# A change to a kernel

A Trainium2 kernel in raw Bass. Each change is traced through the code before it is run; then its result is given, and at the end why.

## The inputs

The reference program's inputs, by name, type and shape:

~~~text
x: float32 [8, 64, 512]
ctx_1024: float32 [8, 1601, 512]
mask_SxS2_ik0: int32 [64, 1601]
L0_xattn_Wq: float32 [512, 512]
L0_xattn_Wk: float32 [512, 512]
L0_xattn_Wv: float32 [512, 512]
L0_xattn_gru_wih: float32 [1536, 512]
L0_xattn_gru_whh: float32 [1536, 512]
L0_xattn_gru_bih: float32 [1536]
L0_xattn_gru_bhh: float32 [1536]
L0_xattn_slot_norm_w: float32 [512]
L0_xattn_input_norm_w: float32 [512]
L0_attn_ln_w: float32 [512]
L0_attn_ln_b: float32 [512]
L0_attn_A_log: float32 [512, 16]
L0_attn_B_mat: float32 [512, 16]
L0_attn_C_mat: float32 [512, 16]
L0_attn_D_vec: float32 [512]
L0_attn_out_w: float32 [512, 512]
L0_attn_out_b: float32 [512]
L0_attn_ln2_w: float32 [512]
L0_attn_ln2_b: float32 [512]
L0_attn_ffn1_w: float32 [2048, 512]
L0_attn_ffn1_b: float32 [2048]
L0_attn_ffn2_w: float32 [512, 2048]
L0_attn_ffn2_b: float32 [512]
L0_ffn_conv_w: float32 [512, 512, 3]
L0_ffn_conv_b: float32 [512]
L0_ffn_wqkv: float32 [1536, 512]
L0_ffn_bqkv: float32 [1536]
L0_ffn_wo: float32 [512, 512]
L0_ffn_bo: float32 [512]
L0_ffn_ln1_g: float32 [512]
L0_ffn_ln1_b: float32 [512]
L0_ffn_gate_w: float32 [512, 8]
L0_ffn_gate_b: float32 [8]
L0_ffn_w1: float32 [8, 512, 2048]
L0_ffn_b1: float32 [8, 2048]
L0_ffn_w2: float32 [8, 2048, 512]
L0_ffn_b2: float32 [8, 512]
L0_ffn_ln2_g: float32 [512]
L0_ffn_ln2_b: float32 [512]
L1_xattn_Wq: float32 [512, 512]
L1_xattn_bq: float32 [512]
L1_xattn_Wk: float32 [512, 512]
L1_xattn_bk: float32 [512]
L1_xattn_Wv: float32 [512, 512]
L1_xattn_bv: float32 [512]
L1_xattn_Wo: float32 [512, 512]
L1_xattn_bo: float32 [512]
L1_attn_Wq: float32 [512, 512]
L1_attn_bq: float32 [512]
L1_attn_Wk: float32 [512, 512]
L1_attn_bk: float32 [512]
L1_attn_Wv: float32 [512, 512]
L1_attn_bv: float32 [512]
L1_attn_Wo: float32 [512, 512]
L1_attn_bo: float32 [512]
L1_ffn_router_w: float32 [512, 8]
L1_ffn_w1: float32 [8, 512, 2048]
L1_ffn_w2: float32 [8, 2048, 512]
~~~

## The kernel

This version passes the check below. Parts that the changes do not touch are left out, as marked.

~~~python
import numpy as np
import concourse.bass as bass
from concourse import mybir
from contextlib import ExitStack, contextmanager
FP32, BF16, I32 = mybir.dt.float32, mybir.dt.bfloat16, mybir.dt.int32
FP32R = mybir.dt.float32r
ALU, ACT, AX = mybir.AluOpType, mybir.ActivationFunctionType, mybir.AxisListType
B, S, D = 8, 64, 512
T = B * S
P = 128
KC = D // P
M = 1601
# ... lines 13 to 30 left out
SMALL += ["s4.wq", "s4.wk", "s4.wv", "s4.wo", "s5.wq", "s5.wk", "s5.wv", "s5.wo"]
AT = {n: i for i, n in enumerate(SMALL)}
VECS = [("slot_w", 4), ("in_w", 4), ("bih", 12), ("bhh", 12), ("ln_w", 4), ("ln_b", 4), ("D", 4), ("out_b", 4),
# ... lines 34 to 50 left out
        self.at, self.per = {}, {}
class Steps:
# ... lines 53 to 55 left out
    def load(self, key, name=None, by=16):
        self.count[key] = self.count.get(key, 0) + by
# ... lines 58 to 63 left out
        self.new.at[name] = self.new.at[other] if other else (self.own_key, self.count[self.own_key], self.inside)
    def done(self, name, back=0):
        key, n, loop = self.marks.at.get(name, (self.own_key, 1, None))
        per, reps = self.marks.per.get((loop, key), (0, 1))
        if loop is None:
            return self.sems[key], n
        if loop == self.inside:
            assert n - per * back >= 0, (name, n, per)
            return self.sems[key], n - per * back + self.i * per
        return self.sems[key], n + per * (reps - 1)
    def last(self, *names, back=0):
        last = {}
        for name in names:
            key, n, _ = self.marks.at.get(name, (self.own_key, 1, None))
            if n >= last.get(key, (0, None))[0]:
# ... lines 79 to 81 left out
        self.new.at[name] = (key, self.count[key], loop)
    def own(self):
        n = self.count.get(self.own_key, 0)
        if self.inside is not None:
            n = n + self.i * self.marks.per.get((self.inside, self.own_key), (0, 1))[0]
        return self.sems[self.own_key], n
    @contextmanager
    def loop(self, eng, name, reps):
        before = dict(self.count)
# ... lines 91 to 94 left out
        for key, n in list(self.count.items()):
            per = n - before.get(key, 0)
# ... lines 97 to 104 left out
def build(nc, marks, new, t, stages=(1, 2, 3, 4, 5, 6)):
    ctx = ExitStack()
    with ctx:
# ... lines 108 to 113 left out
        X = sb("X", [P, KC, T])
        TS = [sb(f"T{k}", [P, KC, T]) for k in range(6)]
# ... lines 116 to 161 left out
        PS = ctx.enter_context(nc.psum_tensor("PS", [P, 8, 512], FP32))
# ... lines 163 to 169 left out
        def bank(k, n=512):
# ... lines 171 to 173 left out
        if 1 in stages:
# ... lines 175 to 181 left out
        if 2 in stages:
            order += [(n, AT[n]) for n in ["s2.out"] + [f"s2.ffn{1 if x[0] == 'a' else 2}_{x[1]}" for x in EXPERT]]
        if 3 in stages:
            order += [(n, AT[n]) for n in SMALL if n.startswith("s3.")] + [("s3.moe", None)]
        for st in (4, 5):
            if st in stages:
                order += [(n, AT[n]) for n in SMALL if n.startswith(f"s{st}.")]
        if 6 in stages:
            order += [("s6.moe", None)]
        slot, before, place = {}, {}, 0
        last = [None] * RING
        for name, tile in order:
# ... lines 194 to 200 left out
            else:
                slot[name] = OWN_SLOT.get(name, place % RING)
# ... lines 203 to 205 left out
        before_wk_high = before.get("s4.wo")
        if 4 in stages:
            before["s4.wo"] = "s4.wk"
            if 5 in stages:
                before["s5.wq"] = "s4.wv"
# ... lines 211 to 215 left out
        if 6 in stages and 5 in stages:
            home6 = [(x, f"spare_loaded{k}", "s4.v3.3") for k, x in enumerate([RA4[1], RA4[2], RB4[2], probs6, SQ1[:, :, :]])]
            home6 += [(ring[slot[f"s5.{w}"]][:, :, :], f"weights_loaded{slot[f's5.{w}']}", f"s5.{w}.used") for w in ("wq", "wk", "wv")]
            home6 += [(RA4[0], "spare_loaded5", "s5.at.T3.3"), (ring[slot["s5.wo"]][:, :, :], f"weights_loaded{slot['s5.wo']}", "s5.wo.used")]
# ... lines 220 to 230 left out
        bank_reader = {}
        def linear_pe(pe, at, tag, terms, banks, outs, after=(), chunks=None):
            for due in at.last(*after):
                pe.wait_ge(*due)
            for n, oc in enumerate(outs):
                k = banks[n % len(banks)]
                if bank_reader.get(k):
# ... lines 238 to 254 left out
        def chunk_steps(name, suffix=""):
            return [f"{name}{c}{suffix}" for c in range(KC)]
        NTG = T // P
        MEAN, RSTD, RSTD2 = (rstd[:, k * P:(k + 1) * P] for k in range(3))
        def norm_var(pe, at, tag, squared):
            if bank_reader.get(6):
# ... lines 261 to 274 left out
        def spread(k0):
            return PS[:, k0:k0 + NTG, 3 * P:4 * P]
        def by_group(a):
            return a.rearrange("p (u t) -> p u t", u=NTG)
        def spread_pe(pe, at, done, ready, x, k0):
            pe.wait_ge(*at.done(ready))
            for u in range(NTG):
                r = slice(u * HD, (u + 1) * HD)
                mm = pe.matmul(PS[:, k0 + u, 3 * P:4 * P], C["ident"][r, u * HD:u * HD + 1].broadcast_to([HD, P]), x[r, :], start=True, stop=True)
            mm.then_inc(*at.step(done))
        def norm_mean(pe, at, tag, x, after, k0=0):
            if bank_reader.get(6):
                pe.wait_ge(*at.done(bank_reader[6]))
            token_sums(pe, at, f"{tag}.mean", x, after, slice(0, P))
            for k in range(k0, k0 + NTG):
                if k != 6 and bank_reader.get(k):
                    pe.wait_ge(*at.done(bank_reader[k]))
            spread_pe(pe, at, f"{tag}.mean.all", f"{tag}.mean.out", MEAN, k0)
        def norm_squares(pe, at, tag, squared):
            token_sums(pe, at, f"{tag}.var", squared, [f"{tag}.square.{c}" for c in range(KC)], slice(P, 2 * P))
            bank_reader[6] = f"{tag}.root"
        def norm_scale(pe, at, tag, k0=0):
            spread_pe(pe, at, f"{tag}.scale", f"{tag}.inverse", RSTD2 if tag == "s2.ln1" else RSTD, k0)
            bank_reader.update({k0 + u: f"{tag}.done" for u in range(NTG)})
        constants = sq[:, :, :].rearrange("p a k -> p (a k)").bitcast(BF16)[:, 0:512]
        def turn_over(pe, at, n, k=7):
            pe.wait_ge(*at.done("idb"))
            if bank_reader.get(k):
# ... lines 303 to 314 stand in the diff
            act.activation(RSTD, PS[:, 6, P:2 * P], ACT.Sqrt, bias=v(eps)).then_inc(*at.step(f"{tag}.root"))
        def norm_act(act, at, tag, eps, xc):
            act.activation(unread[:, :], C["ident"][:, 0:1], ACT.Sqrt).then_inc(*at.step())
            for c in range(KC):
                act.wait_ge(*at.done(f"{tag}.centred.{c}"))
                act.activation(TS[5][:, c, :], xc[:, c, :], ACT.Square).then_inc(*at.step(f"{tag}.square.{c}"))
            norm_root(act, at, tag, eps)
        def norm_centre(dve, at, tag, x, xc, k0=0):
            dve.wait_ge(*at.done(f"{tag}.mean"))
            dve.tensor_copy(MEAN, PS[:, 6, 0:P]).then_inc(*at.step(f"{tag}.mean.out"))
            dve.wait_ge(*at.done(f"{tag}.mean.all"))
            for c in range(KC):
                dve.tensor_tensor(by_group(xc[:, c, :]), by_group(x[:, c, :]), spread(k0), ALU.subtract).then_inc(*at.step(f"{tag}.centred.{c}"))
        def norm_inverse(dve, at, tag):
            dve.wait_ge(*at.done(f"{tag}.root"))
            dve.reciprocal(RSTD, RSTD).then_inc(*at.step(f"{tag}.inverse"))
        def norm_apply(dve, at, tag, xc, y, w=None, b=None, k0=0, cs=range(KC)):
            dve.wait_ge(*at.done(f"{tag}.scale"))
            for c in cs:
                if w:
                    op = dve.scalar_tensor_tensor(out=by_group(y[:, c, :]), in0=by_group(xc[:, c, :]), scalar=v(w, c), in1=spread(k0),
                                                    op0=ALU.mult, op1=ALU.mult)
                else:
                    op = dve.tensor_tensor(by_group(y[:, c, :]), by_group(xc[:, c, :]), spread(k0), ALU.mult)
                op.then_inc(*at.step(f"{tag}.done.{c}"))
                if b:
                    dve.wait_ge(*at.own())
                    dve.tensor_scalar(y[:, c, :], y[:, c, :], v(b, c), None, ALU.add).then_inc(*at.step(f"{tag}.done.{c}"))
            at.same(f"{tag}.done")
        def norm_dve(dve, at, tag, x, y, w=None, b=None, xc=None, k0=0):
            norm_centre(dve, at, tag, x, xc, k0)
            norm_inverse(dve, at, tag)
            norm_apply(dve, at, tag, xc, y, w, b, k0)
# ... lines 348 to 452 left out
        def s1_pe(pe, at):
            def merged(j, kcs):
                g = GATES[j]
                for kc in kcs:
                    k = MBANK[j][kc]
                    if bank_reader.get(k):
# ... lines 459 to 469 left out
            def product(oc):
# ... lines 471 to 474 left out
                if bank_reader.get(k):
# ... lines 476 to 480 left out
            norm_mean(pe, at, "s1.ln", X, [], 2)
# ... lines 482 to 485 left out
            norm_scale(pe, at, "s1.ln", 2)
# ... lines 487 to 489 left out
            for it in range(3):
                L = f"s1.{it}"
                def scores(b, h, between=None):
                    if it and b == 0 and h == 0:
                        turn_over(pe, at, 18, 7)
                    if it and b == 1 and h == 1:
                        turn_over(pe, at, 7, 2)
# ... lines 497 to 511 left out
                def transposes(b, h):
# ... lines 513 to 516 left out
                    for k in (4, 5):
                        if bank_reader.get(k):
# ... lines 519 to 523 left out
                def updates(b, h):
                    m0, mt = HALF[h]
                    if it == 0 and h == 0 and b:
                        turn_over(pe, at, (0, 7, 19, 34)[b], 6)
# ... lines 528 to 530 left out
                    if h == 0 and bank_reader.get(6):
# ... lines 532 to 537 left out
                def totals(b, h):
                    m0, mt = HALF[h]
                    if h == 0 and bank_reader.get(7):
# ... lines 541 to 547 left out
                def turn(b):
                    pe.wait_ge(*at.done(f"{L}.un.{b}"))
                    if bank_reader.get(7):
# ... lines 551 to 557 left out
                for oc in range(KC):
                    if bank_reader.get(oc):
# ... lines 560 to 571 left out
                def recurrent(k, between=None):
                    w, tag, banks, first, last = GRU[k]
                    xh, xl, ready = (SLH, SLL, "state") if w[:3] == "whh" else (SNH, SNL, "update")
                    pe.wait_ge(*at.done(f"{L}.{w}.low"))
                    for oc in range(KC):
# ... lines 577 to 580 left out
                        if first and bank_reader.get(banks + oc):
# ... lines 582 to 635 left out
        def s1_act(act, at):
            def product_out(oc):
                act.wait_ge(*at.done(f"s1.G.{oc}"))
                act.activation(wt("s1.0.G")[:, oc, :], bank(PBANK[oc]), ACT.Copy, scale=v("slot_w", oc)).then_inc(*at.step(f"s1.G.{oc}.out"))
            def merged_out(j, kcs):
                g = GATES[j]
                for kc in kcs:
# ... lines 643 to 647 left out
                    act.activation(SPARE[j][kc], bank(MBANK[j][kc]).rearrange("p (c k) -> p c k", c=KC), ACT.Copy,
                                   scale=v("in_w", kc)).then_inc(*at.step(f"s1.m{g}.{kc}.out"))
# ... lines 650 to 652 left out
            def q_out(L, oc):
                act.wait_ge(*at.done(f"{L}.q.{oc}"))
                act.activation(SN[:, oc, :], bank(oc), ACT.Copy, scale=inws[:, oc:oc + 1]).then_inc(*at.step(f"{L}.q.{oc}.out"))
# ... lines 656 to 676 left out
            for it in range(3):
# ... lines 678 to 759 left out
                for c in range(KC):
                    act.activation(SNH[:, c, :], UP[:, c, :], ACT.Copy).then_inc(*at.step(f"{L}.update.high{c}"))
# ... lines 762 to 773 left out
                if it == 2 and 2 in stages:
# ... lines 775 to 779 left out
        CONV_DVE = 2
        CONV_PE = range(CONV_DVE, KC)
        dve_shares = [(c, 0, B) for c in range(CONV_DVE)]
        pe_from = {c: 0 for c in CONV_PE}
# ... lines 784 to 786 left out
        lag_groups = [(c, g) for c in CONV_PE for g in range(S // LAGS)]
# ... lines 788 to 790 left out
        def diagonals_act(act, at, which):
            act.wait_ge(*at.done("s2.response"))
            for n in which:
# ... lines 794 to 796 left out
                for j in range(g * LAGS, (g + 1) * LAGS):
                    act.activation(diag(c, j), C["ident"], ACT.Copy, scale=kconv[:, c, j:j + 1]).then_inc(*at.step(f"s2.diag.{c}.{g}"))
        def response_dve(dve, at):
            dve.wait_ge(*at.done("s2.powers"))
            dve.tensor_reduce(kconv[:, :, :].rearrange("p c j -> p j c"), pw, AX.X, ALU.add).then_inc(*at.step())
# ... lines 802 to 804 left out
        def s1_dve(dve, at):
# ... lines 806 to 809 left out
            norm_dve(dve, at, "s1.ln", X, SL, xc=SN, k0=2)
# ... lines 811 to 833 left out
            for it in range(3):
# ... lines 835 to 845 left out
                def shifted(b, h):
# ... lines 847 to 853 left out
                    dve.tensor_reduce(mx[:, 0:2 * mt], grouped(x), AX.X, ALU.max).then_inc(*at.step())
                    dve.wait_ge(*at.own())
                    dve.tensor_tensor(grouped(x), grouped(x), spread(mx, mt), ALU.subtract).then_inc(*at.step(f"{L}.sub{h}.{b}"))
                def below_maxima(b, h):
# ... lines 858 to 861 left out
                    dve.tensor_reduce(mx[:, 0:2 * mt], raw, AX.X, ALU.max).then_inc(*at.step())
# ... lines 863 to 869 left out
                def weights(b, h):
# ... lines 871 to 873 left out
                    dve.tensor_reduce(sm[:, 0:2 * mt], grouped(x), AX.X, ALU.add).then_inc(*at.step())
# ... lines 875 to 945 left out
                for c in range(KC):
                    dve.wait_ge(*at.done(f"{L}.update.high{c}"))
                    dve.tensor_tensor(SNL[:, c, :], UP[:, c, :], SNH[:, c, :].bitcast(FP32), ALU.subtract).then_inc(*at.step(f"{L}.update.low{c}"))
# ... lines 949 to 960 left out
                if it == 2 and 2 in stages:
                    response_dve(dve, at)
                low(5)
                for c in range(KC):
                    dve.wait_ge(*at.done(f"{L}.n.{c}"))
                    dve.tensor_tensor(RG[:, c, :], SL[:, c, :], UP[:, c, :], ALU.subtract).then_inc(*at.step())
                    if it == 2:
                        dve.tensor_tensor(X[:, c, :], X[:, c, :], UP[:, c, :], ALU.add).then_inc(*at.step())
                for c in range(KC):
# ... lines 970 to 973 left out
                    if it == 2:
                        dve.tensor_tensor(X[:, c, :], X[:, c, :], RG[:, c, :], ALU.add).then_inc(*at.step(f"x1.{c}"))
                    else:
                        dve.tensor_tensor(SL[:, c, :], UP[:, c, :], RG[:, c, :], ALU.add).then_inc(*at.step(f"{L}.sl.{c}"))
                at.same(f"{L}.sl", None if it < 2 else "x1.3")
            at.same("x1")
        def high_at(k):
            return WH[2] if k == 0 else WH[k % 2]
        def expert_pe(pe, at, tag, w, ahead=None, between=None, turned={}):
# ... lines 983 to 995 left out
            def output(s, k):
                pe.wait_ge(*at.done(w(k) + ".low"))
                for oc in range(KC):
                    if s == 0 and bank_reader.get(4 + oc):
# ... lines 1000 to 1017 left out
            bank_reader.update({k: f"{tag}.h3.{k}.out" for k in range(4)})
        def expert_high(act, at, w, k, ahead=None):
# ... lines 1020 to 1029 left out
        def expert_act(act, at, tag, w, func, bias, raw, made, ahead=None, w_ahead=None, between=None):
# ... lines 1031 to 1054 left out
        def expert_dve(dve, at, tag, w, raw, made, between=None):
# ... lines 1056 to 1061 left out
                        dve.wait_ge(*at.done(f"{tag}.h{s}.{oc}.out"))
                        dve.tensor_tensor(HL[s % 2][:, oc, :], raw[:, oc, :], HH[s % 2][:, oc, :].bitcast(FP32),
                                          ALU.subtract).then_inc(*at.step(f"{tag}.h{s}.{oc}.low"))
                if between and k in between:
                    between[k]()
        def split_act(act, at, tag, x, ready, b):
            for c in range(KC):
                act.wait_ge(*at.done(f"{ready}.{c}"))
                act.activation(XH[:, c, :], x[:, c, :], ACT.Identity, bias=v(b, c)).then_inc(*at.step(f"{tag}.high{c}"))
        def split_dve(dve, at, tag, x, b):
            for c in range(KC):
                dve.wait_ge(*at.done(f"{tag}.high{c}"))
                dve.scalar_tensor_tensor(out=XL[:, c, :], in0=x[:, c, :], scalar=v(b, c), in1=XH[:, c, :].bitcast(FP32),
                                         op0=ALU.add, op1=ALU.subtract).then_inc(*at.step(f"{tag}.split"))
        abc = misc[:, 256:448].rearrange("p (a c n) -> p a c n", a=3, c=KC)
        R2, N2, Y2 = TS[0], TS[1], TS[2]
        xn, y = (a[:, :, :].rearrange("p c (b s) -> p c b s", b=B) for a in (N2, Y2))
        def FFN(k):
            return f"s2.ffn{1 if EXPERT[k][0] == 'a' else 2}_{EXPERT[k][1]}"
        def s2_pool(pool, at):
            pool.wait_ge(*at.done("s2.decay"))
            pool.tensor_tensor(pw[:, 0], abc[:, 1], abc[:, 2], ALU.mult).then_inc(*at.step())
            for j in range(1, S):
                pool.wait_ge(*at.own())
# ... lines 1086 to 1102 stand in the diff
                y = bank(c).rearrange("p (b s) -> p b s", b=B)
                for j in range(S):
                    if j % LAGS == 0:
                        pe.wait_ge(*at.done(f"s2.diag.{c}.{j // LAGS}"))
                    mm = pe.matmul(y[:, pe_from[c]:B, j:S], diag(c, j), xn[:, c, pe_from[c]:B, 0:S - j], start=(j == 0), stop=(j == S - 1))
                    if j % LAGS == LAGS - 1:
                        mm.then_inc(*at.step(f"s2.lags.{c}.{j // LAGS}"))
                bank_reader[c] = f"s2.silu.{c}"
            pe.wait_ge(*at.done("s2.out"))
            for n, c in enumerate((2, 3, 0, 1)):
                pe.wait_ge(*at.done(f"s2.silu.{c}"))
                for oc in range(KC):
                    if n == 0 and oc == 3:
                        pe.wait_ge(*at.done("s2.silu.3"))
                    elif n == 0 and bank_reader.get(oc):
                        pe.wait_ge(*at.done(bank_reader[oc]))
                    mm = pe.matmul(bank(oc), wt("s2.out")[:, c, oc * P:(oc + 1) * P], Y2[:, c, :], start=(n == 0), stop=(n == KC - 1))
                    if n == KC - 1:
                        mm.then_inc(*at.step(f"s2.out.{oc}"))
                        bank_reader[oc] = f"s2.out.{oc}.out"
            at.same("s2.out.used")
            norm_pe(pe, at, "s2.ln2", R2, chunk_steps("s2.out.", ".out"), 22)
            for due in at.last("s2.split", *(f"s2.out.{c}.out" for c in range(KC))):
                pe.wait_ge(*due)
            expert_pe(pe, at, "s2.ffn", FFN)
        def s2_act(act, at):
            if 1 not in stages:
                diagonals_act(act, at, range(EARLY))
            norm_act(act, at, "s2.ln", "eps5", R2)
            act.wait_ge(*at.done("s2.ln1.var"))
            act.activation(RSTD2, RSTD2, ACT.Sqrt, bias=v("eps5")).then_inc(*at.step("s2.ln1.root"))
            diagonals_act(act, at, range(EARLY, len(lag_groups)))
            for c in CONV_PE:
                act.wait_ge(*at.done(f"s2.lags.{c}.{S // LAGS - 1}"))
                n = pe_from[c] * S
                act.activation(Y2[:, c, n:T], bank(c)[:, n:T], ACT.Silu).then_inc(*at.step(f"s2.silu.{c}"))
            act.wait_ge(*at.done("s2.conv"))
            for c, b0, b1 in dve_shares:
                act.activation(Y2[:, c, b0 * S:b1 * S], Y2[:, c, b0 * S:b1 * S], ACT.Silu).then_inc(*at.step(f"s2.silu.{c}"))
            at.same("s2.silu")
            expert_high(act, at, FFN, 0)
            norm_act(act, at, "s2.ln2", "eps5", N2)
            split_act(act, at, "s2", N2, "s2.ln2.done", "ln2_b")
            expert_act(act, at, "s2.ffn", FFN, ACT.Gelu, lambda k: v("ffn1_b", k), TS[3], 1)
# ... lines 1147 to 1153 stand in the diff
            dve.wait_ge(*at.own())
            dve.tensor_tensor(RSTD2, RSTD2, PS[:, 6, P:2 * P], ALU.mult).then_inc(*at.step("s2.ln1.var"))
            dve.wait_ge(*at.done("s2.ln1.root"))
# ... lines 1157 to 1163 stand in the diff
            for j in range(1, S):
                for c, b0, b1 in dve_shares:
                    dve.wait_ge(sems["vector_done"], at.count["vector_done"] - len(dve_shares) + 1)
                    dve.scalar_tensor_tensor(out=y[:, c, b0:b1, j:S], in0=xn[:, c, b0:b1, 0:S - j], scalar=kconv[:, c, j:j + 1],
                                                 in1=y[:, c, b0:b1, j:S], op0=ALU.mult, op1=ALU.add).then_inc(*at.step("s2.conv"))
            norm_apply(dve, at, "s2.ln", R2, R2, k0=4)
            for c in range(KC):
                dve.wait_ge(*at.done(f"s2.out.{c}"))
                dve.wait_ge(*at.own())
                dve.scalar_tensor_tensor(out=R2[:, c, :], in0=bank(c), scalar=v("out_b", c), in1=R2[:, c, :],
                                             op0=ALU.add, op1=ALU.add).then_inc(*at.step(f"s2.out.{c}.out"))
            at.same("s2.res", "s2.out.3.out")
            dve.wait_ge(*at.own())
            norm_dve(dve, at, "s2.ln2", R2, N2, w="ln2_w", xc=N2)
            split_dve(dve, at, "s2", N2, "ln2_b")
            for c in range(KC):
                dve.tensor_tensor(X[:, c, :], X[:, c, :], R2[:, c, :], ALU.add).then_inc(*at.step())
            expert_dve(dve, at, "s2.ffn", FFN, TS[3], 1)
            for c in range(KC):
                dve.wait_ge(*at.done(f"s2.ffn.y{c}"))
                dve.wait_ge(*at.own())
                dve.scalar_tensor_tensor(out=X[:, c, :], in0=bank(4 + c), scalar=v("ffn2_b", c), in1=X[:, c, :],
                                             op0=ALU.add, op1=ALU.add).then_inc(*at.step(f"s2.ffn.y{c}.out"))
            at.same("x2", "s2.ffn.y3.out")
# ... lines 1188 to 1197 left out
        def scores_pe(pe, at, tag, Q, K, bp):
            if bp:
                pe.wait_ge(*at.done(f"{tag}.raw{bp - 1}"))
            else:
                for k in range(G):
                    if bank_reader.get(k):
# ... lines 1204 to 1211 left out
            if bp == NBP - 1:
                bank_reader.update({k: f"{tag}.raw{bp}" for k in range(G)})
        def values_of(pe, at, tag, V, bp):
            for g in range(KC):
# ... lines 1216 to 1218 left out
                if bank_reader.get(k):
# ... lines 1220 to 1224 left out
            if bank_reader.get(7):
# ... lines 1226 to 1234 left out
        def attn_act(act, at, tag):
            def exps(bp):
                act.wait_ge(*at.done(f"{tag}.sub{bp}"))
                act.activation(raw5[bp % 2], raw5[bp % 2], ACT.Exp, scale=HD ** -0.5).then_inc(*at.step(f"{tag}.exp{bp}"))
# ... lines 1239 to 1248 left out
        def attn_dve(dve, at, tag, O, mask, values):
            def maxima(bp):
# ... lines 1251 to 1255 left out
                if mask:
# ... lines 1257 to 1259 left out
                    dve.tensor_reduce(m, x, AX.X, ALU.max).then_inc(*at.step())
# ... lines 1261 to 1263 left out
                dve.tensor_reduce(m.rearrange("p (a g) -> p a g", a=G), ps, AX.X, ALU.max).then_inc(*at.step())
# ... lines 1265 to 1268 left out
            def normalise(bp):
                x, sm = raw5[bp % 2], sums[bp % 2]
                dve.wait_ge(*at.done(f"{tag}.exp{bp}"))
                dve.tensor_reduce(sm, x, AX.X, ALU.add).then_inc(*at.step())
# ... lines 1273 to 1296 left out
        def values_pe(pe, at, tag, w, x, banks, tts=range(T // P)):
            for tt in tts:
                k = banks[tt % len(banks)]
                if bank_reader.get(k):
# ... lines 1301 to 1309 left out
        def values_dve(dve, at, tag, V, bias, banks, tts=range(T // P)):
# ... lines 1311 to 1327 left out
        def gate_pe(pe, at, tag, x, w, ready, k):
            if bank_reader.get(k):
# ... lines 1330 to 1348 left out
        def gate_dve(dve, at, tag, bias, k):
# ... lines 1350 to 1353 left out
            dve.tensor_reduce(gst[:, 0:4], ga, AX.X, ALU.max).then_inc(*at.step())
# ... lines 1355 to 1357 left out
            dve.tensor_reduce(gst[:, 4:8], ga, AX.X, ALU.add).then_inc(*at.step())
# ... lines 1359 to 1370 left out
        def linear3_pe(pe, at, tag, w, banks):
            pe.wait_ge(*at.done(w + ".low"))
            for oc in range(KC):
                if bank_reader.get(banks[oc]):
                    pe.wait_ge(*at.done(bank_reader[banks[oc]]))
                for c in range(KC):
                    if oc == 0:
                        pe.wait_ge(*at.done(f"s3.x3.low{c}"))
# ... lines 1379 to 1382 left out
        def s3_pool(pool, at):
            low_part(pool, at, "s3.conv0", TAPH[0])
            low_part(pool, at, "s3.conv1", TAPH[1])
            if 2 in stages:
# ... lines 1387 to 1401 left out
        def s3_pe(pe, at):
            norm_mean(pe, at, "s3.ln", X, chunk_steps("s2.ffn.y", ".out") if 2 in stages else ["x"])
            turn_over(pe, at, 5)
            norm_squares(pe, at, "s3.ln", TS[5])
            turn_over(pe, at, 5)
            bank_reader.update({k: "s3.ln.centred.3" for k in range(KC)})
            for k in (4, 5, 7):
                if bank_reader.get(k):
                    pe.wait_ge(*at.done(bank_reader[k]))
            norm_scale(pe, at, "s3.ln", 4)
            pe.wait_ge(*at.done("s3.pad"))
            for oc in range(KC):
                if bank_reader.get(oc):
# ... lines 1415 to 1418 left out
            turn_over(pe, at, 8, 0)
# ... lines 1420 to 1449 left out
            norm_pe(pe, at, "s3.ln1", X3, [f"s3.o.{c}.out" for c in range(KC)], 22)
# ... lines 1451 to 1457 left out
            for i in range(E_):
                expert_pe(pe, at, f"s3.moe{i}", MOE(i), f"s3.moe{i - 1}" if i else None,
                          {0: lambda: gate_pe(pe, at, "s3.g", X3, 0, chunk_steps("s3.x4."), 4), 1: lambda: gate_turn_pe(pe, at, "s3.g", 4), 2: gates_turned} if i == 0 else None, {} if i else {(2, 3): "s3.gT.out"})
            norm_pe(pe, at, "s3.ln2", X3, chunk_steps("s3.x5."), 22)
        def s3_act(act, at):
# ... lines 1463 to 1479 left out
            norm_act(act, at, "s3.ln1", "eps5", X3)
            split_act(act, at, "s3", X3, "s3.ln1.done", "ln1_b")
# ... lines 1482 to 1489 left out
        def s3_dve(dve, at):
# ... lines 1491 to 1494 left out
            norm_centre(dve, at, "s3.ln", X, TS[0])
            norm_inverse(dve, at, "s3.ln")
            dve.wait_ge(*at.done("s3.ln.scale"))
# ... lines 1498 to 1503 left out
            for c in range(KC):
                dve.wait_ge(*at.done(f"s3.cv.{c}.out"))
                dve.tensor_tensor(X3L[:, c, :], X3[:, c, :], X3H[:, c, :].bitcast(FP32), ALU.subtract).then_inc(*at.step(f"s3.x3.low{c}"))
# ... lines 1507 to 1513 left out
            norm_dve(dve, at, "s3.ln1", X3, X3, w="ln1_g", xc=X3)
# ... lines 1515 to 1538 left out
            norm_dve(dve, at, "s3.ln2", X3, acc, w="ln2_g", b="ln2b3", xc=X3)
            dve.wait_ge(*at.own())
            for c in range(KC):
                dve.tensor_tensor(X[:, c, :], X[:, c, :], acc[:, c, :], ALU.add).then_inc(*at.step(f"x3.{c}"))
            at.same("x3")
        KT = RC[:, 0:KC * MP].rearrange("p (g m) -> p g m", g=KC)
        VT = RB[:, 0:MT * D].rearrange("p (m d) -> p m d", d=D)
        N4, Q4, O4 = TS[0], TS[2], TS[3]
# ... lines 1547 to 1572 left out
        SCALE = HD ** -0.5
        W4 = {}
        if 4 in stages:
# ... lines 1576 to 1583 left out
            return turned_last if i == PN - 1 else turned[(6 * g + i) % 4].rearrange("p m q -> p (m q)")
        def scored(r):
            return (CTX0 - SW, MP - SW) if r else (0, CTX0)
        def scored_of(x, x_far, r):
            return x_far if r else x[:, 0:2 * CTX0].rearrange("p (a m) -> p a m", a=2)[:, :, 0:SW]
        def s4_pool(pool, at):
            if 3 in stages:
                pool.wait_ge(*at.done("s3.x5"))
            pool.memset(KT[:, :, n0 * P + M1:MP], 0.0).then_inc(*at.step("s4.pad"))
            pool.memset(kconv[:, 2:4, :], 0.0).then_inc(*at.step("s4.inv.zero"))
            for b in range(B):
                N, L = f"s4.{b}", f"s4.{b - 1}"
                m0, mt = HALF[0]
                if b:
                    pool.wait_ge(*at.done(f"{L}.V0"))
                pool.dma_start(CT[0][:, :, :], t["ctxT"][b, :, :, 0:mt * P]).then_inc(*at.load("ctxT_loaded00", f"{N}.ct0"))
                pool.wait_ge(*at.done(f"{N}.ct0"))
                if b == 0:
                    pool.wait_ge(*at.done("s4.ln.done"))
                pool.tensor_copy(CH[0][:, :, :], CT[0][:, :, :]).then_inc(*at.step(f"{N}.high0"))
                pool.wait_ge(*at.own())
                pool.tensor_tensor(CL[0][:, :, :], CT[0][:, :, :], CH[0][:, :, :].bitcast(FP32), ALU.subtract).then_inc(*at.step(f"{N}.low0"))
                m0, mt = HALF[1]
                if b:
# ... lines 1608 to 1614 stand in the diff
                if h and oc == KC - 1:
                    return wrapped[:, c, :]
                return w[:, c, oc * P + h * S:(oc + 1) * P + h * S]
            def keys(b, h, ns=range(8)):
                N = f"s4.{b}"
                if ns[0] == 0:
                    if b == 0 and h:
                        pe.wait_ge(*at.done("s4.wrapped"))
                    pe.wait_ge(*at.done(f"{N}.low{h}"))
                for n in ns:
                    oc = n // 2
                    m = slice(*KCOLS[h][n % 2])
                    w = m.stop - m.start
                    if n >= 4:
                        pe.wait_ge(*at.done(f"{N}.K{h}.{n - 4}.out"))
                    elif h:
                        pe.wait_ge(*at.done(f"{N}.K0.{n + 4}.out"))
                    elif b:
                        pe.wait_ge(*at.done(f"s4.{b - 1}.m{KC - 1}.1.{n // 2}"))
                    else:
                        pe.wait_ge(*at.done(f"s4.q.{n}.out"))
                        pe.wait_ge(*at.done("s4.wk.low"))
                    for c in range(KC):
                        high, low = key_columns(wkh, WRAP[0], c, oc, h), key_columns(wkl, WRAP[1], c, oc, h)
# ... lines 1639 to 1748 left out
            bank_reader.update({k: f"{N}.m3.1.{k // 2}" for k in range(4)})
            bank_reader.update({4: f"{N}.t{BLOCKS - 1}.out", 5: f"{N}.t{BLOCKS - 3}.out", 6: f"{N}.o3.out", 7: f"{N}.t{BLOCKS - 2}.out"})
            linear_pe(pe, at, "s4.wo_", [("s4.wo", O4)], (0, 1, 2, 3), range(KC), [f"{N}.o3.out"])
# ... lines 1752 to 1756 left out
        def s4_act(act, at):
# ... lines 1758 to 1777 left out
            def exps(b, g, q):
# ... lines 1779 to 1781 left out
                act.activation(x, x, ACT.Exp, bias=least4[g % 2][q][:, 1:2], scale=-1.0,
# ... lines 1783 to 1795 left out
                    if g == 0:
                        for i in (4, 5, 6):
                            turn_out(b, g * PN + i)
                        exps(b, g + 1, 0)
                        exps(b, g + 1, 1)
                    elif g < 3:
                        exps(b, g + 1, 0)
                        for i in (4, 5, 6):
                            turn_out(b, g * PN + i)
                        exps(b, g + 1, 1)
                        if g == 2 and b + 1 < B:
                            keys_out(b + 1, 0, range(0, 1))
                    else:
                        turn_out(b, g * PN + 4)
                        if b + 1 < B:
                            keys_out(b + 1, 0, range(1, 2))
                        turn_out(b, g * PN + 6)
                if b + 1 < B:
                    keys_out(b + 1, 0, range(2, 8))
        def s4_dve(dve, at):
            dve.wait_ge(*at.done("mask"))
            if 1 in stages:
                dve.wait_ge(*at.done("x1"))
            dve.tensor_scalar(keep, PR[:, 0, :].bitcast(I32), 0, None, ALU.not_equal).then_inc(*at.step())
            dve.wait_ge(*at.own())
# ... lines 1821 to 1827 stand in the diff
            dve.wait_ge(*at.own())
            for to, of in zip(WRAP, W4["wk"]):
                dve.tensor_copy(to[:, :, 0:S], of[:, :, D - S:D].bitcast(FP32)).then_inc(*at.step())
                dve.tensor_copy(to[:, :, S:P], of[:, :, 0:S].bitcast(FP32)).then_inc(*at.step("s4.wrapped"))
            for c in range(KC):
                dve.wait_ge(*at.done(f"s4.q.{c}.out"))
            def maxima(b, g, h):
                N, a = f"s4.{b}", g % 2
                for p in (0, 1):
                    low = least4[a][p]
                    dve.wait_ge(*at.done(f"{N}.S{g}.{h}.{p}"))
                    if h:
                        dve.wait_ge(*at.done(f"{N}.m{g}.0.{p}"))
                    dve.tensor_tensor_reduce(out=scored_of(prob[2 * a + p], far[2 * a + p], h), in0=PS[:, 2 * p:2 * p + 2, 0:SW], in1=scored_of(maskneg, farmask, h),
                                             scale=-SCALE, scalar=low[:, 0:1] if h else 3e38, op0=ALU.add, op1=ALU.min,
                                             accum_out=low[:, h:h + 1]).then_inc(*at.step(f"{N}.m{g}.{h}.{p}"))
            def inverse(b, g):
                dve.wait_ge(*at.done(f"s4.{b}.exp{g}.1"))
                if g or b:
                    dve.wait_ge(*at.done(f"s4.{b}.t{g * PN - 1}" if g else f"s4.{b - 1}.t{BLOCKS - 1}"))
                else:
                    dve.wait_ge(*at.done("s4.inv.zero"))
                for u in (0, 1):
                    r = slice(u * S, (u + 1) * S)
                    dve.reciprocal(INV[r, :, u, :], total4[g % 2][r, :].unsqueeze(2).broadcast_to([S, 2, HD])).then_inc(*at.step(f"s4.{b}.inv{g}"))
# ... lines 1853 to 1869 left out
            for b in range(B):
# ... lines 1871 to 1884 left out
                for g in range(KC):
# ... lines 1886 to 1892 left out
                    inverse(b, g)
# ... lines 1894 to 1902 left out
            for c in range(KC):
                dve.wait_ge(*at.done(f"s4.wo_.{c}"))
                dve.scalar_tensor_tensor(out=X[:, c, :], in0=bank(c), scalar=v("bo4", c), in1=X[:, c, :],
                                             op0=ALU.add, op1=ALU.add).then_inc(*at.step(f"s4.wo_.{c}.out"))
            at.same("x4", "s4.wo_.3.out")
        N5, Q5, K5, V5, O5 = TS[0], TS[1], TS[2], TS[3], TS[4]
        trig = RC[:, 4200:4200 + 2 * T].rearrange("p (a s) -> p a s", a=2)
        def rotate_pe(pe, at, tag, x, of, cs, k0):
            for c in cs:
                pe.wait_ge(*at.done(f"{of}.{c}.out"))
                if bank_reader.get(k0 + c):
                    pe.wait_ge(*at.done(bank_reader[k0 + c]))
                pe.matmul(bank(k0 + c), C["rot"], x[:, c, :], start=True, stop=True).then_inc(*at.step(f"{tag}.{c}"))
                bank_reader[k0 + c] = f"{tag}.{c}.out"
        def rotate_dve(dve, at, tag, x, tmp, banks):
            for c in range(KC):
                dve.wait_ge(*at.done(f"{tag}.{c}"))
                dve.tensor_tensor(tmp[:, c, :], bank(banks[c]), trig[:, 1, :], ALU.mult).then_inc(*at.step(f"{tag}.{c}.out"))
                dve.tensor_tensor(x[:, c, :], x[:, c, :], trig[:, 0, :], ALU.mult).then_inc(*at.step())
                dve.wait_ge(*at.own())
                dve.tensor_tensor(x[:, c, :], x[:, c, :], tmp[:, c, :], ALU.add).then_inc(*at.step(f"{tag}.done"))
        def s5_pool(pool, at):
            if 4 in stages:
                pool.wait_ge(*at.done("s4.S3.1.1"))
            pool.dma_start(trig, t["trig"]).then_inc(*at.load("mask_loaded", "trig"))
            if 4 in stages:
# ... lines 1929 to 1935 stand in the diff
                rotate_pe(pe, at, "s5.qr", Q5, "s5.q", (c,), 0)
            for c in range(KC):
                rotate_pe(pe, at, "s5.kr", K5, "s5.k", (c,), 4)
                values_pe(pe, at, "s5.v", "s5.wv", N5, (0, 1, 2, 3), range(c, c + 1))
            pe.wait_ge(*at.done("s5.kr.done"))
            scores_pe(pe, at, "s5.at", Q5, K5, 0)
            scores_pe(pe, at, "s5.at", Q5, K5, 1)
            scores_pe(pe, at, "s5.at", Q5, K5, 2)
            for bp in range(NBP):
                values_of(pe, at, "s5.at", V5, bp)
                if bp + 3 < NBP:
                    scores_pe(pe, at, "s5.at", Q5, K5, bp + 3)
            linear_pe(pe, at, "s5.o", [("s5.wo", O5)], (0, 1, 2, 3), range(KC), ["s5.at.O3.out"])
        def s5_act(act, at):
            norm_act(act, at, "s5.ln", "eps5", N5)
            linear_out(act, at, "s5.q", (0, 1, 2, 3), range(KC), lambda ps, c: act.activation(Q5[:, c, :], ps, ACT.Identity, bias=v("bq5", c)))
# ... lines 1952 to 1958 stand in the diff
            values_dve(dve, at, "s5.v", V5, "bv5", (0, 1, 2, 3))
            attn_dve(dve, at, "s5.at", O5, True, lambda bp: None)
            for c in range(KC):
                dve.wait_ge(*at.done(f"s5.o.{c}"))
                dve.scalar_tensor_tensor(out=X[:, c, :], in0=bank(c), scalar=v("bo5", c), in1=X[:, c, :],
                                             op0=ALU.add, op1=ALU.add).then_inc(*at.step(f"s5.o.{c}.out"))
            at.same("x5", "s5.o.3.out")
        N6, SELG, SELT, EIN = TS[0], TS[3], TS[4], TS[5]
        XTH, XTL, XF, SELR = SLL, HH[0], RB4[1], part("select", "T2")
        YS = TS[1]
        HS = [RC[:, 2048:2560], RC[:, 2560:3072]]
        HT = [RC[:, 3072 + 512 * k:3584 + 512 * k].rearrange("p (c s) -> p c s", c=KC) for k in (0, 1)]
        oh = RC[:, 128:160].rearrange("p (a e) -> p a e", e=E_)
        val = RC[:, 160:192].rearrange("p (a e) -> p a e", e=E_)
        ahead6 = RC[:, 96:128].rearrange("p (a e) -> p a e", e=E_)
        gate6, idx6, pos6, over6, slot6 = (RC[:, 192 + 4 * k:196 + 4 * k] for k in range(5))
        POS6 = PS[:, 0, 2 * P:2 * P + 32].rearrange("p (a e) -> p a e", e=E_)
        STEPS6 = FS * E_ // 2
        def s6_pool(pool, at):
            for tt in range(4):
                pool.wait_ge(*at.done(f"s6.xf{tt}"))
                pool.tensor_tensor(XTL[:, tt, :], XF[:, tt, :], XTH[:, tt, :].bitcast(FP32), ALU.subtract).then_inc(*at.step(f"s6.xl{tt}"))
        def s6_pe(pe, at):
            norm_pe(pe, at, "s6.ln", X, chunk_steps("s5.o.", ".out") if 5 in stages else ["x"])
            def tokens_turned(tt):
                k = 4 + tt
                if bank_reader.get(k):
# ... lines 1986 to 1990 left out
            gate_pe(pe, at, "s6.g", N6, 1, chunk_steps("s6.ln.done."), 0)
# ... lines 1992 to 1995 left out
            turn_over(pe, at, 14, 1)
# ... lines 1997 to 2000 left out
            turn_over(pe, at, 8, 1)
            pe.wait_ge(*at.done("s6.pos.out"))
            for k in (1, 2, 3):
                if bank_reader.get(k):
# ... lines 2005 to 2019 left out
            def hidden(i, cs):
                j, s = divmod(i, FS)
                if cs[0] == 0:
# ... lines 2023 to 2026 left out
                for c in cs:
# ... lines 2028 to 2033 left out
                if cs[-1] == KC - 1:
# ... lines 2035 to 2108 left out
        def s6_dve(dve, at):
            dve.memset(ahead6[:, 0, :], 0.0).then_inc(*at.step())
            norm_dve(dve, at, "s6.ln", X, N6, xc=N6)
# ... lines 2112 to 2117 left out
            dve.tensor_reduce(gst[:, 0:4], ga, AX.X, ALU.max).then_inc(*at.step())
# ... lines 2119 to 2123 left out
            dve.tensor_reduce(idx6, val, AX.X, ALU.min).then_inc(*at.step())
# ... lines 2125 to 2137 left out
            dve.tensor_reduce(pos6, val, AX.X, ALU.add).then_inc(*at.step())
# ... lines 2139 to 2147 left out
            dve.tensor_reduce(gst[:, 4:8], ga, AX.X, ALU.add).then_inc(*at.step())
# ... lines 2149 to 2156 left out
            def add_part(j):
                for dc in range(KC):
# ... lines 2159 to 2161 left out
                    dve.tensor_tensor(X[:, dc, :], X[:, dc, :], bank(5 + (4 + 4 * j + dc) % 3), ALU.add).then_inc(*at.step(f"s6.part{j}.{dc}.out"))
# ... lines 2163 to 2174 left out
        def _(sync):
            at = Steps(sems, "out_stored", marks, new)
            for dst, src in ((X[:, :, :], t["x"]), (sq[:, :, :], t["squares"]), (vec[:, :], t["vecs"])):
# ... lines 2178 to 2211 left out
            for c in range(KC):
                sync.wait_ge(*at.done(f"s6.part{E_ // 2 - 1}.{c}.out"))
                sync.dma_start(t["out"][:, c, :], X[:, c, :]).then_inc(*at.load("out_stored", "stored"))
            sync.wait_ge(sems["out_stored"], 16 * KC)
        @block.gpsimd
        def _(pool):
            at = Steps(sems, "pool_done", marks, new)
            if 1 in stages:
# ... lines 2220 to 2222 left out
            for s, part in ((2, s2_pool), (3, s3_pool), (4, s4_pool), (5, s5_pool), (6, s6_pool)):
                if s in stages:
                    part(pool, at)
        @block.scalar
        def _(act):
# ... lines 2228 to 2230 left out
            for s, part in ((1, s1_act), (2, s2_act), (3, s3_act), (4, s4_act), (5, s5_act), (6, s6_act)):
                if s in stages:
                    part(act, at)
        @block.tensor
        def _(pe):
# ... lines 2236 to 2239 left out
            for s, part in ((1, s1_pe), (2, s2_pe), (3, s3_pe), (4, s4_pe), (5, s5_pe), (6, s6_pe)):
                if s in stages:
                    part(pe, at)
        @block.vector
        def _(dve):
            at = Steps(sems, "vector_done", marks, new)
            dve.wait_ge(*at.done("x"))
            dve.tensor_copy(idb[:, :], C["ident"]).then_inc(*at.step("idb", AHEAD))
            for s, part in ((1, s1_dve), (2, s2_dve), (3, s3_dve), (4, s4_dve), (5, s5_dve), (6, s6_dve)):
                if s in stages:
# ... lines 2250 to 2253 left out
def layout(i):
# ... lines 2255 to 2271 left out
    src = dict(slot_w=g + "slot_norm_w", in_w=g + "input_norm_w", bih=g + "gru_bih", bhh=g + "gru_bhh", ln_w=a0 + "ln_w",
               ln_b=a0 + "ln_b", D=a0 + "D_vec", out_b=a0 + "out_b", ln2_w=a0 + "ln2_w", ln2_b=a0 + "ln2_b",
# ... lines 2274 to 2321 left out
~~~

## The check

Each version is built for the chip and then run in the instruction-level simulator with its race detector on. The run must end, and the outputs must be finite and agree with the reference within bounds. A version can fail by a data race, a semaphore race, a deadlock, NaN or inf, wrong values, a read of memory that it has not written, or a refusal by the build. The simulator fills memory that was never written with NaN and refuses most reads of bytes that still belong to an earlier tile.

## Change 1, to the kernel above

~~~diff
--- before.py
+++ after.py
@@ -303,12 +303,12 @@
                 pe.wait_ge(*at.done(bank_reader[k]))
             for _ in range(n):
                 pe.matmul(bank(k), idb[:, :], constants, start=True, stop=True)
-        def norm_pe(pe, at, tag, x, after, n=10):
-            norm_mean(pe, at, tag, x, after)
+        def norm_pe(pe, at, tag, x, after, n=10, k0=0):
+            norm_mean(pe, at, tag, x, after, k0)
             turn_over(pe, at, 5)
             norm_squares(pe, at, tag, TS[5])
             turn_over(pe, at, 5)
-            norm_scale(pe, at, tag)
+            norm_scale(pe, at, tag, k0)
             turn_over(pe, at, n)
         def norm_root(act, at, tag, eps):
             act.wait_ge(*at.done(f"{tag}.var"))
@@ -1086,17 +1086,17 @@
                 pool.tensor_tensor(pw[:, j], pw[:, j - 1], abc[:, 0], ALU.mult).then_inc(*at.step("s2.powers"))
             expert_low(pool, at, FFN, 0)
         def s2_pe(pe, at):
-            norm_mean(pe, at, "s2.ln", X, chunk_steps("x1.") if 1 in stages else ["x"])
-            turn_over(pe, at, 5)
+            norm_mean(pe, at, "s2.ln", X, chunk_steps("x1.") if 1 in stages else ["x"], 4)
+            turn_over(pe, at, 5, 0)
             norm_squares(pe, at, "s2.ln", TS[5])
-            turn_over(pe, at, 14)
-            for k in range(4, 8):
-                if k != 6 and bank_reader.get(k):
-                    pe.wait_ge(*at.done(bank_reader[k]))
-            norm_scale(pe, at, "s2.ln1")
-            spread_pe(pe, at, "s2.ln.scale", "s2.ln.inverse", RSTD, 4)
-            bank_reader.update({k: "s2.ln.done" for k in range(4, 8)})
+            turn_over(pe, at, 14, 0)
+            norm_scale(pe, at, "s2.ln1", 4)
+            turn_over(pe, at, 5, 0)
             for c in CONV_PE:
+                if c == CONV_PE[1]:
+                    pe.wait_ge(*at.done("s2.ln1.done"))
+                    spread_pe(pe, at, "s2.ln.scale", "s2.ln.inverse", RSTD, 4)
+                    bank_reader.update({k: "s2.ln.done" for k in range(4, 8)})
                 pe.wait_ge(*at.done(f"s2.ln1.done.{c}"))
                 if bank_reader.get(c):
                     pe.wait_ge(*at.done(bank_reader[c]))
@@ -1147,7 +1147,7 @@
         def s2_dve(dve, at):
             if 1 not in stages:
                 response_dve(dve, at)
-            norm_centre(dve, at, "s2.ln", X, R2)
+            norm_centre(dve, at, "s2.ln", X, R2, 4)
             norm_inverse(dve, at, "s2.ln")
             dve.wait_ge(*at.own())
             dve.tensor_tensor(RSTD2, RSTD, RSTD, ALU.mult).then_inc(*at.step())
@@ -1157,7 +1157,7 @@
             dve.reciprocal(RSTD2, RSTD2).then_inc(*at.step())
             dve.wait_ge(*at.own())
             dve.tensor_tensor(RSTD2, RSTD2, RSTD, ALU.mult).then_inc(*at.step("s2.ln1.inverse"))
-            norm_apply(dve, at, "s2.ln1", R2, N2, "ln_w", "ln_b", cs=(2, 3, 0, 1))
+            norm_apply(dve, at, "s2.ln1", R2, N2, "ln_w", "ln_b", k0=4, cs=(2, 3, 0, 1))
             dve.wait_ge(*at.own())
             for c, b0, b1 in dve_shares:
                 dve.tensor_scalar(Y2[:, c, b0 * S:b1 * S], N2[:, c, b0 * S:b1 * S], kconv[:, c, 0:1], None, ALU.mult).then_inc(*at.step("s2.conv"))
@@ -1608,7 +1608,7 @@
                     pool.wait_ge(*at.done(f"{L}.t{BLOCKS - 1}"))
                 pool.dma_start(CT[1][:, :, :], t["ctxT"][b, :, :, m0 * P:(m0 + mt) * P]).then_inc(*at.load("ctxT_loaded01", f"{N}.ct1"))
         def s4_pe(pe, at):
-            norm_pe(pe, at, "s4.ln", X, chunk_steps("x3.") if 3 in stages else ["x"])
+            norm_pe(pe, at, "s4.ln", X, chunk_steps("x3.") if 3 in stages else ["x"], 7, 2)
             linear_pe(pe, at, "s4.q", [("s4.wq", N4)], (0, 1, 2, 3), range(KC), chunks="s4.ln.done")
             (wkh, wkl), (wvh, wvl) = W4["wk"], W4["wv"]
             def key_columns(w, wrapped, c, oc, h):
@@ -1821,7 +1821,7 @@
             dve.tensor_scalar(maskneg[:, :], keep, -NEG, NEG, ALU.mult, ALU.add).then_inc(*at.step())
             dve.tensor_reduce(flag, keep, AX.X, ALU.max).then_inc(*at.step("s4.flag"))
             dve.tensor_tensor(FOLD, C["ident"][:, 0:S], C["ident"][:, S:P], ALU.add).then_inc(*at.step("s4.fold"))
-            norm_dve(dve, at, "s4.ln", X, N4, xc=N4)
+            norm_dve(dve, at, "s4.ln", X, N4, xc=N4, k0=2)
             for w in ("wk", "wv"):
                 dve.wait_ge(*at.done(f"s4.{w}.high"))
                 dve.tensor_tensor(W4[w][1][:, :, :], wt(f"s4.{w}")[:, :, :], W4[w][0][:, :, :].bitcast(FP32), ALU.subtract).then_inc(*at.step(f"s4.{w}.low"))
@@ -1929,7 +1929,7 @@
                 pool.wait_ge(*at.done("s4.v3.3"))
             attn_pool(pool, at, "s5.at")
         def s5_pe(pe, at):
-            norm_pe(pe, at, "s5.ln", X, chunk_steps("s4.wo_.", ".out") if 4 in stages else ["x"])
+            norm_pe(pe, at, "s5.ln", X, chunk_steps("s4.wo_.", ".out") if 4 in stages else ["x"], 7, 2)
             linear_pe(pe, at, "s5.q", [("s5.wq", N5)], (0, 1, 2, 3), range(KC), chunks="s5.ln.done")
             for c in range(KC):
                 linear_pe(pe, at, "s5.k", [("s5.wk", N5)], (4 + c,), (c,))
@@ -1952,7 +1952,7 @@
             linear_out(act, at, "s5.k", (4, 5, 6, 7), range(KC), lambda ps, c: act.activation(K5[:, c, :], ps, ACT.Identity, bias=v("bk5", c)))
             attn_act(act, at, "s5.at")
         def s5_dve(dve, at):
-            norm_dve(dve, at, "s5.ln", X, N5, xc=N5)
+            norm_dve(dve, at, "s5.ln", X, N5, xc=N5, k0=2)
             dve.wait_ge(*at.done("trig"))
             rotate_dve(dve, at, "s5.qr", Q5, TS[4], (0, 1, 2, 3))
             rotate_dve(dve, at, "s5.kr", K5, TS[5], (4, 5, 6, 7))
~~~

### Trace

1. The hunks, in order.
- `norm_pe` gains `k0=0` and hands it to `norm_mean` and `norm_scale`.
- `s2_pe`: the mean spread and the `s2.ln1` scale spread move from banks 0..3 to 4..7. The three `turn_over` calls write bank 0. The explicit wait loop over banks 4, 5, 7 goes. The `s2.ln.scale` spread moves between conv chunks 2 and 3, behind a wait on `s2.ln1.done`.
- `s2_dve`: `norm_centre` reads `spread(4)`, and the `s2.ln1` `norm_apply` also uses `k0=4`.
- `s4_pe` and `s5_pe`: `norm_pe(..., 7, 2)`, so seven trailing turn-overs and banks 2..5.
- `s4_dve` and `s5_dve`: `k0=2`.

2. Bank geometry. `NTG = T // P` is 4, and `spread(k0)` is `PS[:, k0:k0 + NTG, 3 * P:4 * P]`, columns 384..511 of four banks. For k0=2 these are banks 2, 3, 4, 5; for k0=4 they are 4, 5, 6, 7. The statistics stay in bank 6: the mean in columns 0..127, the variance in 128..255. With k0=4 the third spread bank is therefore the statistics bank itself.

3. Do turn-overs destroy a live spread? `pe.matmul(bank(k), idb[:, :], constants, start=True, stop=True)` fills 512 columns. In stage 2 the three calls around `s2.ln` and `s2.ln1` now name bank 0, outside 4..7. In stages 4 and 5 they use the default bank 7, outside 2..5. Bank 0's earlier reader is tested by `if bank_reader.get(k):` in `turn_over`. No spread is overwritten.

4. Does the mean spread into bank 6 meet the copy of the mean? `spread_pe` waits for `s2.ln.mean.out`, the increment of `dve.tensor_copy(MEAN, PS[:, 6, 0:P])`, so that read is complete. Banks 4, 5 and 7 are covered by the loop in `norm_mean`; bank 6 by its first wait. The later variance group's `start=True` clears bits, not data, as the Trainium skill's PSUM page states, so columns 384..511 of bank 6 keep their values.

5. Is there DVE reading of bank 6 while PE writes the variance there? The vector queue runs `for c in range(KC)` with `dve.tensor_tensor(by_group(xc[:, c, :]), by_group(x[:, c, :]), spread(k0), ALU.subtract)`.
- c=0: reads banks 4..7, increments `s2.ln.centred.0`.
- c=1, 2, 3: the same read follows, with no wait between them.

ACT follows chunk by chunk: `act.wait_ge(*at.done(f"{tag}.centred.{c}"))`, then `square.{c}`. So `square.0` can complete while the vector engine is still on chunks 1 to 3.

PE then runs `token_sums(pe, at, f"{tag}.var", squared, [f"{tag}.square.{c}" for c in range(KC)], slice(P, 2 * P))`, which writes bank 6. If the sum waits per chunk, its c=0 matmuls need only `square.0`, hence only `centred.0`.

6. Does `token_sums` wait per chunk? Its body is left out. The printed callers bear on it. Each hands over four names, one per chunk, although whole-tensor marks exist: `at.same("x1")` and `at.same("x3")` are recorded, yet `chunk_steps("x1.")` and `chunk_steps("x3.")` are passed. The squares are also stepped under four separate names, where `split_dve` uses the single name `{tag}.split` when only the end matters. A wait on all four through `at.last` is not excluded by a printed line, but the per-chunk reading is much the better supported.

7. What happens under that reading. PE chunk 0 writes bank 6, columns 128..255, after `square.0`. DVE's centring of chunk 1, 2 or 3 reads bank 6, columns 384..511. No semaphore joins the two: PE has seen `centred.0` alone, and DVE's next wait is for `s2.ln.root`, after all centring. The columns differ, but the Trainium skill's PSUM page says a TensorE write and a VectorE read of one bank and quadrant collide whatever the columns. `PS[:, ...]` on the DVE side covers all four quadrants.

Timing does not help. A centring pass over 512 fp32 elements and one `Square` take similar times, so PE reaches bank 6 about when DVE is on chunk 2. Before the change the centring read banks 0..3, disjoint from bank 6.

8. The `s2.ln1` scale. `spread_pe` waits for `s2.ln1.inverse`. That comes after the DVE product reading `PS[:, 6, P:2 * P]`, by two `at.own()` waits, and after ACT's root. Banks 4..7 are then written with no open reader. `norm_apply(..., k0=4, cs=(2, 3, 0, 1))` waits for `s2.ln1.scale`. These accesses are ordered.

9. The late `s2.ln.scale`. `CONV_PE` is `range(2, 4)`, so `CONV_PE[1]` is 3. PE does conv chunk 2, then waits for `s2.ln1.done`, marked after chunk 1's bias add, the last of `cs`. All reads of the old scale are then finished. DVE's `norm_apply(..., "s2.ln", ..., k0=4)` waits for `s2.ln.scale`. The DVE convolution between them needs nothing from PE, so no cycle forms. `RSTD` is next rewritten by `s2.ln2.root`, behind later PE work.

10. Conv and output banks. Banks 0..3 no longer carry `s2.ln1.done`; they keep stage 1's readers, which conv chunks 2 and 3 and `s2.out` still wait for. Bank 0 turn-overs precede `s2.out` on the same PE queue, where matmuls complete in order.

11. Stages 4 and 5. `norm_mean` waits for the readers of 2, 3, 4, 5, and statistics in bank 6 lie outside them, so step 7's conflict has no counterpart. `norm_scale` records `s4.ln.done` for 2..5. `linear_pe` on bank 0 may start on early chunks while DVE reads 2..5, which are different banks; before bank 2 it meets `bank_reader`. In stage 5, K's banks 4 and 5 also carry `s5.ln.done`. DVE gets `k0=2` in both stages, matching PE.

12. Weighing. Steps 3, 4 and 8 to 11 close. What stays open is bank 6 in stage 2: variance matmuls of early chunks against centring of later ones. The one doubt is the unprinted body of `token_sums`; a wait on all four squares would order everything. On the call sites, the expected outcome is an unordered PE write and DVE read in bank 6, reported as a PSUM conflict before any value is compared.

Verdict before the run: it fails with a data race (chance of passing: 33 in 100).

### Result

The version failed with a data race.

~~~text
PsumBankConflict: PSUM bank conflict (core 0): PE WRITE(PS) and the earlier DVE READ(PS) both use PSUM bank 6, partitions 0-31, and nothing orders them: the earlier instruction is DVE instruction #425 and engine PE is only synchronized with DVE instructions through #422.
Prior Instruction I-20465 : DVE TensorTensor out=[dt.float32@T0_set+1536:[[2048, 128], [1, 512]]] in=[dt.float32@X_set+1536:[[2048, 128], [1, 512]], dt.float32@PS_set+2432:[[4096, 128], [512, 4], [1, 128]]] op=AluOpType.subtract  update:S[vector_done]++1
Current Instruction I-6462 :  PE Matmult wait:S[scalar_done]>=384 out=[dt.float32@PS_set+3200:[[4096, 32], [1, 128]]] in=[dt.float32@T5_set:[[2048, 128], [1, 128]], dt.float32@sq_set+128:[[896, 128], [1, 32]]] start_tensor_calc=True stop_tensor_calc=False tile_size=(128, 32) tile_position=(0, 0) 
~~~

## Trying a fix

Steps 5 to 7 found it. DVE #425 reads `X_set+1536`, chunk 3 of the centring; PE is synchronized only through #422, three earlier, chunk 0. `token_sums` needs a wait for `s2.ln.centred.3`, in `s2_pe` alone: other printed centring spreads avoid bank 6.

~~~diff
--- before.py
+++ after.py
@@ -1089,4 +1089,5 @@
             norm_mean(pe, at, "s2.ln", X, chunk_steps("x1.") if 1 in stages else ["x"], 4)
             turn_over(pe, at, 5, 0)
+            pe.wait_ge(*at.done("s2.ln.centred.3"))
             norm_squares(pe, at, "s2.ln", TS[5])
             turn_over(pe, at, 14, 0)
~~~

The wait puts all four centring reads of banks 4..7 before the first variance matmul. The vector engine reaches `s2.ln.centred.3` after `s2.ln.mean.all`, which PE has already signalled, so no cycle forms. No count changes, since a wait adds no increment. The remaining risk is a second conflict in stages 4 or 5, or in left-out stage 1 readers, hidden by the first; the printed waits make that unlikely. Chance of passing: 88 in 100.

The patched version passed the check.

The run confirms that the wait before `norm_squares` orders the bank 6 accesses, and that no later fault appears under the check; the patched version was not run on a chip. The patch cures the fault and keeps every line of the change. It gives up the overlap of early variance matmuls with later centring. Another place to mend is the bank choice: a mean spread and centring on banks without bank 6.

## Why change 1 failed

The deciding rule is in the message: the same bank and partitions, with nothing ordering the two accesses. The Trainium skill's PSUM page agrees that a TensorE write and a VectorE read of one bank and quadrant collide even at disjoint columns. Before the change the centring read banks 0 to 3, so no wait was needed. On a chip, where this was not run, an overlap of the two raises a collision error and the read can return wrong data.

The trace in hindsight. Step 5 decided it, with step 7 carrying it to the collision.

One detail of step 8 is false: between the DVE product and `s2.ln1.inverse` stand the wait for `s2.ln1.root` and a single `at.own()` wait, not two; the order it claims holds. One detail of step 6 is false as well: not every call hands over four names, since `norm_mean(pe, at, "s1.ln", X, [], 2)` passes an empty list on to `token_sums`. Step 6 rested on the left-out body of `token_sums`, inferred from its callers; the message settles that doubt, since the matmul on chunk 0 ran with PE ordered only through chunk 0's subtraction. Step 7's timing was an estimate and was not needed: the check goes by order. The order in steps 8 and 9 and the bank choice in step 11 are kept in the patched version.

To carry over. When an operand moves to other PSUM banks, check whether another engine accesses one of them in the same quadrants with nothing ordering that access against every read of the operand; disjoint columns there do not separate a PE write from a DVE read.
